# A change to a kernel

A Trainium2 kernel in Tile. Each change is traced through the code before it is run; then its result is given, and at the end why.

## The inputs

From the reference program:

~~~python
kernel_name = 'mk_gnn_resnorm_d1_gnn_r8_220b8f'
_drawn_inputs = setup_inputs
def setup_inputs(seed: int=0):
    np.random.seed(seed)
    _w = jnp.asarray
    def _rec_inputs():
        import jax
        import jax.numpy as jnp
        _gk = jax.random.key(seed)
        x = -0.0005121 + 1.001 * jax.random.normal(jax.random.fold_in(_gk, 1), (6250, 64), jnp.float32)
        _s = jax.random.randint(jax.random.fold_in(_gk, 2), (100000,), 0, 6250, jnp.int32)
        _d = jax.random.randint(jax.random.fold_in(_gk, 3), (100000,), 0, 6250, jnp.int32)
        _loop = jnp.arange(6250, dtype=jnp.int32)
        src = jnp.concatenate([_s, _d, _loop])
        dst = jnp.concatenate([_d, _s, _loop])
        _o = jnp.argsort(dst, stable=True)
        src = src[_o]
        dst = dst[_o]
        edge_attr_64 = -8.16379e-05 + 0.999858 * jax.random.normal(jax.random.fold_in(_gk, 11), (206250, 64), jnp.float32)
        return (x, src, dst, edge_attr_64)
    x, src, dst, edge_attr_64 = _rec_inputs()
    def _L0_gnn_setup():
        import jax, jax.numpy as jnp
        import numpy as np
        N = 6250
        EG = 200000
        IN = 64
        OUT = 64
        H = 4
        D = OUT // H
        key = jax.random.key(seed)
        ks = jax.random.split(key, 12)
        s = 1.0 / np.sqrt(IN)
        return {'x': jax.random.normal(ks[0], (N, IN), jnp.float32), 'edge_attr': jax.random.normal(ks[1], (EG, IN), jnp.float32), 'edge_index': jax.random.randint(ks[2], (2, EG), 0, N, jnp.int32), 'Wq': jax.random.uniform(ks[3], (OUT, IN), jnp.float32, -s, s), 'bq': jax.random.uniform(ks[4], (OUT,), jnp.float32, -s, s), 'Wk': jax.random.uniform(ks[5], (OUT, IN), jnp.float32, -s, s), 'bk': jax.random.uniform(ks[6], (OUT,), jnp.float32, -s, s), 'We': jax.random.uniform(ks[7], (OUT, IN), jnp.float32, -s, s), 'be': jax.random.uniform(ks[8], (OUT,), jnp.float32, -s, s), 'Wv': jax.random.uniform(ks[9], (OUT, IN), jnp.float32, -s, s), 'bv': jax.random.uniform(ks[10], (OUT,), jnp.float32, -s, s)}
    _L0_gnn_all = _L0_gnn_setup()
    _L0_gnn_in = {k: v for k, v in _L0_gnn_all.items() if k in ('Wq', 'bq', 'Wk', 'bk', 'We', 'be', 'Wv', 'bv')}
    del _L0_gnn_all
    return {'x': x, 'src': src, 'dst': dst, 'edge_attr_64': edge_attr_64, 'L0_gnn_Wq': _L0_gnn_in['Wq'], 'L0_gnn_bq': _L0_gnn_in['bq'], 'L0_gnn_Wk': _L0_gnn_in['Wk'], 'L0_gnn_bk': _L0_gnn_in['bk'], 'L0_gnn_We': _L0_gnn_in['We'], 'L0_gnn_be': _L0_gnn_in['be'], 'L0_gnn_Wv': _L0_gnn_in['Wv'], 'L0_gnn_bv': _L0_gnn_in['bv']}
def setup_inputs(seed=0):
    import zlib
    import numpy as np
    out = dict(_drawn_inputs(seed))
    spreads = {}
    factors = {'L0_gnn_bq': 2.919}
    for name, (base, spread) in spreads.items():
        noise = np.random.default_rng([zlib.crc32(name.encode()), seed]).standard_normal(out[name].shape)
        drawn = base * np.exp(spread * noise) if base else spread * noise
        out[name] = jnp.asarray(drawn.astype(out[name].dtype))
    for name, factor in factors.items():
        out[name] = (out[name] * factor).astype(out[name].dtype)
    return out
~~~

## The kernel

This version passes the check below.

~~~python
from contextlib import ExitStack
import concourse.bass as bass
import concourse.tile as tile
from concourse import mybir
from concourse._compat import with_exitstack
F32 = mybir.dt.float32
BF16 = mybir.dt.bfloat16
I32 = mybir.dt.int32
AF = mybir.ActivationFunctionType
OP = mybir.AluOpType
AX = mybir.AxisListType
P = 128
N = 6250
C = 64
H = 4
D = C // H
E = 206250
T = -(-E // P)
G = 8
NG = -(-T // G)
NR2 = -(-NG // 2)
NB = 50
NR = P * NB
HB = P // 2
W = 42
CB = 10
KVB = 6
PAD = N
SPARE = N + 1
TABLES = 4
BIG = N // P
REST = N - BIG * P
def tiles_of(g):
    return min(G, T - g * G)
def layer_norm(nc, pool, acc, p, b):
    mean = pool.tile([P, b], F32, name="mean")[:p]
    nc.vector.tensor_reduce(mean, acc, axis=AX.X, op=OP.add)
    nc.vector.tensor_scalar(mean, mean, 1.0 / C, None, op0=OP.mult)
    nc.vector.tensor_sub(acc, acc, mean[:, :, None].to_broadcast([p, b, C]))
    sq = pool.tile([P, b, C], F32, name="sq")[:p]
    nc.scalar.activation(sq, acc, AF.Square)
    var = pool.tile([P, b], F32, name="var")[:p]
    nc.vector.tensor_reduce(var, sq, axis=AX.X, op=OP.add)
    nc.vector.tensor_scalar(var, var, 1.0 / C, 1e-5, op0=OP.mult, op1=OP.add)
    nc.scalar.activation(var, var, AF.Sqrt)
    nc.vector.reciprocal(var, var)
    nc.vector.tensor_mul(acc, acc, var[:, :, None].to_broadcast([p, b, C]))
@with_exitstack
def tile_gnn(ctx: ExitStack, tc: tile.TileContext, x, xT, wT, bias, beT, weT, eT, src, dst, dst_rows,
             out):
    nc = tc.nc
    consts = ctx.enter_context(tc.tile_pool(name="consts", bufs=1))
    dram = ctx.enter_context(tc.tile_pool(name="dram", bufs=1, space=bass.MemoryType.DRAM))
    ctx.enter_context(tc.manual_schedule())
    kv_tab = dram.tile([NR, 2 * C], F32, name="kv_tab")
    q_tab = dram.tile([NR, C], F32, name="q_tab")
    q3_tab = dram.tile([3, NR, C], BF16, name="q3_tab")
    q_sb = consts.tile([P, NB, C], F32, name="q_sb")
    kv_v = kv_tab.rearrange("(p b) c -> p b c", p=P)
    q_v = q_tab.rearrange("(p b) c -> p b c", p=P)
    q3_v = q3_tab.rearrange("i (p b) c -> i p b c", p=P)
    w_sb = consts.tile([C + 1, 3 * C], F32, name="w_sb")
    nc.sync.dma_start(w_sb[:C, :], wT)
    nc.sync.dma_start(w_sb[C:C + 1, :], bias)
    src_i = consts.tile([P, T], I32, name="src_i")
    dst_i = consts.tile([P, T], I32, name="dst_i")
    kvs = [consts.tile([P, G, 2 * C], F32, name=f"kv{i}") for i in range(KVB)]
    diff = consts.tile([P, P], I32, name="diff")
    nc.gpsimd.iota(diff, pattern=[[1, P]], base=0, channel_multiplier=-1)
    col_i = consts.tile([P, P], I32, name="col_i")
    nc.gpsimd.iota(col_i, pattern=[[1, P]], base=0, channel_multiplier=0)
    row_i = consts.tile([P, 1], I32, name="row_i")
    nc.gpsimd.iota(row_i, pattern=[[0, 1]], base=0, channel_multiplier=1)
    ident = consts.tile([P, P], F32, name="ident")
    ident_b = consts.tile([P, P], BF16, name="ident_b")
    col = consts.tile([P, P], BF16, name="col")
    row = consts.tile([P, 1], F32, name="row")
    roww = consts.tile([P, 1], F32, name="roww")
    ones_b = consts.tile([3, P], BF16, name="ones_b")
    key = consts.tile([P, T], BF16, name="key")
    base = consts.tile([NR2, 2], I32, name="base")
    blocks = consts.tile([NR2, 2, 2], I32, name="blocks")
    key_rows = consts.tile([NR2, 2, G * P], BF16, name="key_rows")
    n_wide = consts.tile([1, 1], I32, name="n_wide")
    we_sb = consts.tile([P, 2 * C], F32, name="we_sb")
    be_p = consts.tile([3, G, C], BF16, name="be_p")
    with tc.tile_pool(name="nodes", bufs=1) as nodes, \
            tc.tile_pool(name="chunks", bufs=2) as chunks, \
            tc.tile_pool(name="npsum", bufs=4, space=bass.MemoryType.PSUM) as npsum:
        xT_sb = nodes.tile([C + 1, NR], F32, name="xT_sb")
        for i in range(NB // CB):
            s = slice(i * CB * P, (i + 1) * CB * P)
            (nc.sync, nc.scalar)[i % 2].dma_start(xT_sb[:C, s], xT[:, s])
        nc.vector.memset(xT_sb[C:C + 1, :], 1.0)
        nc.sync.dma_start(src_i, src)
        rows_i = nodes.tile([NR2, 2, G * P], I32, name="rows_i")
        nc.scalar.dma_start(rows_i, dst_rows)
        be_sb = nodes.tile([1, G, C], F32, name="be_sb")
        for j in range(G):
            nc.scalar.dma_start(be_sb[:, j, :], beT)
        nc.scalar.dma_start(dst_i, dst)
        nc.vector.memset(we_sb, 0.0)
        nc.sync.dma_start(we_sb[:C, :C], weT)
        nc.sync.dma_start(we_sb[C:, C:], weT)
        nc.vector.tensor_scalar(w_sb[:, :C], w_sb[:, :C], 1.0 / D ** 0.5, None, op0=OP.mult)
        nc.vector.tensor_scalar(ident, diff, 0.0, None, op0=OP.is_equal)
        nc.vector.tensor_copy(ident_b, ident)
        nc.vector.tensor_copy(col, col_i)
        nc.vector.tensor_copy(row, row_i)
        ge = nodes.tile([P, 1], F32, name="ge")
        nc.vector.tensor_scalar(ge, row, W - 0.5, None, op0=OP.is_gt)
        nc.vector.scalar_tensor_tensor(roww, ge, -float(W), row, op0=OP.mult, op1=OP.add)
        nc.vector.tensor_scalar(ge, roww, W - 0.5, None, op0=OP.is_gt)
        nc.vector.scalar_tensor_tensor(roww, ge, -float(W), roww, op0=OP.mult, op1=OP.add)
        nc.vector.memset(ones_b, 1.0)
        def edge_bias():
            parts = [nodes.tile([1, G, C], BF16, name=f"be_{i}") for i in range(3)]
            be_r = nodes.tile([1, G, C], F32, name="be_r")
            nc.vector.tensor_copy(parts[0], be_sb)
            nc.vector.tensor_sub(be_r, be_sb, parts[0])
            nc.vector.tensor_copy(parts[1], be_r)
            nc.vector.tensor_sub(be_r, be_r, parts[1])
            nc.vector.tensor_copy(parts[2], be_r)
            for i in range(3):
                nc.scalar.dma_start(be_p[i:i + 1], parts[i])
        def destinations():
            rows_f = nodes.tile([NR2, 2, G * P], F32, name="rows_f")
            nc.vector.tensor_copy(rows_f, rows_i)
            most = nodes.tile([NR2, 2], F32, name="most")
            nc.vector.tensor_reduce(most, rows_f, axis=AX.X, op=OP.max)
            least = nodes.tile([NR2, 2], F32, name="least")
            nc.vector.tensor_reduce(least, rows_f, axis=AX.X, op=OP.min)
            nc.vector.tensor_copy(base, least)
            nc.vector.tensor_sub(most, most, least)
            nc.vector.tensor_scalar(most, most, W - 0.5, None, op0=OP.is_gt)
            wide = nodes.tile([NR2, 1], F32, name="wide")
            nc.vector.tensor_reduce(wide, most, axis=AX.X, op=OP.add)
            one = nodes.tile([NR2, 1], F32, name="one")
            nc.vector.memset(one, 1.0)
            pw = npsum.tile([1, 1], F32, name="ps")
            nc.tensor.matmul(pw, wide, one, start=True, stop=True)
            nc.vector.tensor_copy(n_wide, pw)
            first = nodes.tile([NR2, 2], I32, name="first")
            nc.vector.tensor_scalar(first, base, 6, None, op0=OP.logical_shift_right)
            start = nodes.tile([NR2, 2], F32, name="start")
            nc.vector.tensor_copy(start, first)
            nc.vector.tensor_scalar(start, start, 1.0, None, op0=OP.add)
            up = nodes.tile([NR2, 2], I32, name="up")
            nc.vector.tensor_copy(up, start)
            nc.vector.tensor_scalar(blocks[:, :, 0], up, 1, None, op0=OP.logical_shift_right)
            nc.vector.tensor_scalar(blocks[:, :, 1], first, 1, None, op0=OP.logical_shift_right)
            nc.vector.tensor_tensor(key_rows, rows_f,
                                    least[:, :, None].to_broadcast([NR2, 2, G * P]), op=OP.subtract)
        def keys():
            key_i = nodes.tile([P, T], I32, name="key_i")
            nc.vector.tensor_scalar(key_i, dst_i, P - 1, None, op0=OP.bitwise_and)
            nc.vector.tensor_copy(key, key_i)
        for i in range(NB // CB):
            bs = slice(i * CB, (i + 1) * CB)
            kv_sb = chunks.tile([P, CB, 2 * C], F32, name="kv_sb")
            for b in range(0, CB, 2):
                ps = npsum.tile([P, 2, 3 * C], F32, name="ps")
                for u in range(2):
                    c0 = (i * CB + b + u) * P
                    nc.tensor.matmul(ps[:, u, :], xT_sb[:, c0:c0 + P], w_sb, start=True, stop=True)
                nc.scalar.activation(kv_sb[:, b:b + 2, :], ps[:, :, :2 * C], AF.Copy)
                nc.vector.tensor_copy(q_sb[:, i * CB + b:i * CB + b + 2, :], ps[:, :, 2 * C:])
            nc.sync.dma_start(kv_v[:, bs, :], kv_sb)
            q3 = chunks.tile([P, 3, CB, C], BF16, name="q3")
            rest = chunks.tile([P, CB, C], F32, name="rest")
            nc.scalar.activation(q3[:, 0], q_sb[:, bs, :], AF.Copy)
            nc.vector.tensor_sub(rest, q_sb[:, bs, :], q3[:, 0])
            nc.scalar.activation(q3[:, 1], rest, AF.Copy)
            nc.vector.tensor_sub(q3[:, 2], rest, q3[:, 1])
            for j in range(3):
                nc.sync.dma_start(q3_v[j, :, bs, :], q3[:, j])
            if i == 2:
                destinations()
                edge_bias()
            if i == 3:
                keys()
    def edge_values(pe, et, n):
        nc.tensor.matmul(pe[:, :n, :], ones_b, be_p[:, :n, :], start=True, stop=False,
                         skip_group_check=True)
        for u in range(n // 2):
            nc.tensor.matmul(pe[:, 2 * u:2 * u + 2, :], et[:, u, :], we_sb, start=False,
                             stop=u == n // 2 - 1, skip_group_check=True)
    def gather_kv(g, j):
        t = g * G + j
        nc.gpsimd.indirect_dma_start(
            out=kvs[g % KVB][:, j, :], out_offset=None, in_=kv_tab[:, :],
            in_offset=bass.IndirectOffsetOnAxis(ap=src_i[:, t:t + 1], axis=0))
    for g in range(KVB - 1):
        for j in range(G):
            gather_kv(g, j)
    rv = nc.values_load(n_wide[0:1, 0:1], min_val=0, max_val=NR2 * 2)
    with tc.If(rv == 0) as branch:
        with tc.tile_pool(name="loads", bufs=5) as loads, \
                tc.tile_pool(name="work", bufs=2) as work, \
                tc.tile_pool(name="accp", bufs=1) as accp, \
                tc.tile_pool(name="psum", bufs=2, space=bass.MemoryType.PSUM) as psum:
            ET, QW, TO, OH, PE, PQ, SC, M3, PA = ({} for _ in range(9))
            at = {}
            acc = accp.tile([P, NB, 3, C], F32, name="acc")
            nc.vector.memset(acc, 0.0)
            nc.sync.dma_start(acc[:, :BIG, 0, :], x[:BIG * P, :].rearrange("(b p) c -> p b c", p=P))
            nc.sync.dma_start(acc[:REST, BIG, 0, :], x[BIG * P:, :])
            def values(tile_, g, engine, most):
                if (g // 2, engine) not in at:
                    _, v = nc.values_load_multi_w_load_instructions(
                        tile_[g // 2:g // 2 + 1], engines=[engine], min_val=0, max_val=most)
                    at[g // 2, engine] = v
                return at[g // 2, engine]
            def fetch(g):
                n = tiles_of(g)
                ET[g] = loads.tile([P, G // 2, P], F32, name="et")
                nc.sync.dma_start(ET[g][:, :n // 2, :], eT[:, g * G // 2:g * G // 2 + n // 2, :])
                QW[g] = loads.tile([3 * W, C], BF16, name="qw")
                v = values(base, g, mybir.EngineType.SP, N)[g % 2]
                for i in range(3):
                    nc.sync.dma_start(QW[g][i * W:(i + 1) * W, :], q3_tab[i, bass.ds(v, W), :])
            def gather(g):
                for j in range(tiles_of(g)):
                    gather_kv(g, j)
            def spread(g):
                PB = []
                for b in range(-(-tiles_of(g) // 4)):
                    pb = psum.tile([P, 4, P], F32, name="pb")
                    nc.tensor.matmul(pb, ident_b[:NR2, g // 2:g // 2 + 1].to_broadcast([NR2, P]),
                                     key_rows[:, g % 2, b * 4 * P:(b + 1) * 4 * P],
                                     start=True, stop=True)
                    PB.append(pb)
                return PB
            def edges(g):
                PE[g] = psum.tile([P, G, C], F32, name="pe")
                edge_values(PE[g], ET[g], tiles_of(g))
            def onehot_rows(g, PB, b):
                if b == 0:
                    TO[g] = work.tile([3 * W, G, P], BF16, name="to")
                if b < len(PB):
                    nc.vector.tensor_scalar(TO[g][:, 4 * b:4 * b + 4, :], PB[b][:3 * W],
                                            roww[:3 * W], None, op0=OP.is_equal)
            def onehot_edges(g):
                n = tiles_of(g)
                OH[g] = work.tile([P, G, P], BF16, name="of")
                nc.vector.tensor_tensor(OH[g][:, :n, :], col[:, None, :].to_broadcast([P, n, P]),
                                        key[:, g * G:g * G + n, None].to_broadcast([P, n, P]),
                                        op=OP.is_equal)
            def queries(g):
                PQ[g] = psum.tile([P, G, C], F32, name="pq")
                for j in range(tiles_of(g)):
                    nc.tensor.matmul(PQ[g][:, j, :], TO[g][:, j, :], QW[g], start=True, stop=True)
            def scores(g):
                n = tiles_of(g)
                prod = work.tile([P, G, C], F32, name="prod")
                nc.vector.tensor_mul(prod[:, :n, :], kvs[g % KVB][:, :n, :C], PQ[g][:, :n, :])
                nc.vector.tensor_mul(prod[:, :n, :], prod[:, :n, :], PE[g][:, :n, :])
                SC[g] = work.tile([P, G, H], F32, name="score")
                nc.vector.tensor_reduce(SC[g][:, :n, :],
                                        prod[:, :n, :].rearrange("p g (h d) -> p g h d", h=H),
                                        axis=AX.X, op=OP.add)
                nc.vector.tensor_scalar(SC[g][:, :n, :], SC[g][:, :n, :], -5.0, 5.0,
                                        op0=OP.max, op1=OP.min)
                nc.scalar.activation(SC[g][:, :n, :], SC[g][:, :n, :], AF.Exp)
            def message(g):
                n = tiles_of(g)
                M3[g] = work.tile([P, G, 3, C], BF16, name="msg3")
                msg = work.tile([P, G, C], F32, name="msg")
                nc.vector.tensor_mul(msg[:, :n, :].rearrange("p g (h d) -> p g h d", h=H),
                                     kvs[g % KVB][:, :n, C:].rearrange("p g (h d) -> p g h d", h=H),
                                     SC[g][:, :n, :, None].to_broadcast([P, n, H, D]))
                nc.scalar.activation(M3[g][:, :n, 0, :], msg[:, :n, :], AF.Copy)
                return msg
            def message_rest(g, msg):
                n = tiles_of(g)
                nc.vector.tensor_sub(msg[:, :n, :], msg[:, :n, :], M3[g][:, :n, 0, :])
                nc.scalar.activation(M3[g][:, :n, 1, :], msg[:, :n, :], AF.Copy)
            def message_last(g, msg):
                n = tiles_of(g)
                nc.vector.tensor_sub(M3[g][:, :n, 2, :], msg[:, :n, :], M3[g][:, :n, 1, :])
            def sums(g):
                n = tiles_of(g)
                PA[g] = psum.tile([P, 3, C], F32, name="pa")
                for j in range(n):
                    nc.tensor.matmul(PA[g], OH[g][:, j, :], M3[g][:, j], start=j == 0, stop=j == n - 1)
            def add(g):
                v = values(blocks.rearrange("r a b -> r (a b)"), g, mybir.EngineType.DVE, NB - 1)
                for i in range(2):
                    s = slice(i * HB, (i + 1) * HB)
                    b = bass.ds(v[g % 2 * 2 + i], 1)
                    nc.vector.tensor_add(acc[s, b], acc[s, b], PA[g][s, None])
            for g in range(4):
                fetch(g)
            PB = spread(0)
            edges(0)
            onehot_rows(0, PB, 0)
            onehot_rows(0, PB, 1)
            onehot_edges(0)
            for g in range(NG + 1):
                more = g + 1 < NG
                if g + 4 < NG:
                    fetch(g + 4)
                if g < NG:
                    queries(g)
                if g:
                    sums(g - 1)
                if more:
                    PB = spread(g + 1)
                    edges(g + 1)
                if g < NG:
                    scores(g)
                    if more:
                        onehot_rows(g + 1, PB, 0)
                    msg = message(g)
                    if g + KVB - 1 < NG:
                        gather(g + KVB - 1)
                    if more:
                        onehot_rows(g + 1, PB, 1)
                    message_rest(g, msg)
                    if more:
                        onehot_edges(g + 1)
                    message_last(g, msg)
                if g:
                    add(g - 1)
            B = BIG + 1
            y = accp.tile([P, B, C], F32, name="y")
            nc.vector.tensor_add(y, acc[:, :B, 0], acc[:, :B, 1])
            nc.vector.tensor_add(y, y, acc[:, :B, 2])
            layer_norm(nc, accp, y, P, B)
            nc.sync.dma_start(out[:BIG * P, :].rearrange("(b p) c -> p b c", p=P), y[:, :BIG, :])
            nc.sync.dma_start(out[BIG * P:, :], y[:REST, BIG, :])
    with branch.Else():
        sums = [dram.tile([NR, C], F32, name=f"sums{i}") for i in range(TABLES)]
        with tc.tile_pool(name="gconsts", bufs=1) as gc, \
                tc.tile_pool(name="gloads", bufs=3) as loads, \
                tc.tile_pool(name="ggath", bufs=4) as gath, \
                tc.tile_pool(name="gwork", bufs=2) as work, \
                tc.tile_pool(name="gpsum", bufs=2, space=bass.MemoryType.PSUM) as psum:
            zeros = gc.tile([P, NB * C], F32, name="zeros")
            nc.vector.memset(zeros, 0.0)
            for s in sums:
                nc.scalar.dma_start(s.rearrange("(p n) c -> p (n c)", p=P), zeros)
            nc.sync.dma_start(q_v, q_sb)
            upto = gc.tile([P, P], F32, name="upto")
            nc.vector.tensor_scalar(upto, diff, 0.0, None, op0=OP.is_le)
            spare = gc.tile([P, 1], F32, name="spare")
            nc.vector.tensor_scalar(spare, row, float(SPARE), None, op0=OP.add)
            dst_f = gc.tile([P, T], F32, name="dst_f")
            nc.vector.tensor_copy(dst_f, dst_i)
            dst_s = gc.tile([P, T], F32, name="dst_s")
            nc.vector.tensor_scalar(dst_s, dst_f, spare, None, op0=OP.subtract)
            ET, Q, AGG, IDX = {}, {}, {}, {}
            def load(g):
                n = tiles_of(g) // 2
                ET[g] = loads.tile([P, G // 2, P], F32, name="get")
                nc.sync.dma_start(ET[g][:, :n, :], eT[:, g * G // 2:g * G // 2 + n, :])
            def gather(g, j):
                if j == 0:
                    Q[g] = gath.tile([P, G, C], F32, name="gq")
                t = g * G + j
                if g >= KVB - 1:
                    gather_kv(g, j)
                nc.gpsimd.indirect_dma_start(
                    out=Q[g][:, j, :], out_offset=None, in_=q_tab[:, :],
                    in_offset=bass.IndirectOffsetOnAxis(ap=dst_i[:, t:t + 1], axis=0))
            def scatter(g, j):
                nc.gpsimd.indirect_dma_start(
                    out=sums[(g * G + j) % TABLES][:, :],
                    out_offset=bass.IndirectOffsetOnAxis(ap=IDX[g][:, j:j + 1], axis=0),
                    in_=AGG[g][:, j, :], in_offset=None, compute_op=OP.add)
            def compute(g):
                n = tiles_of(g)
                t0 = g * G
                same = work.tile([P, G, P], F32, name="same")
                count = work.tile([P, G], F32, name="count")
                for b in range(n // 4):
                    pb = psum.tile([P, 4, P], F32, name="gpb")
                    for i in range(4):
                        t = t0 + 4 * b + i
                        nc.tensor.transpose(pb[:, i, :], dst_f[:, t:t + 1].to_broadcast([P, P]), ident)
                    for i in range(4):
                        j = 4 * b + i
                        nc.vector.scalar_tensor_tensor(
                            same[:, j, :], pb[:, i, :], dst_f[:, t0 + j:t0 + j + 1], upto,
                            op0=OP.is_equal, op1=OP.mult, accum_out=count[:, j:j + 1])
                rows = work.tile([P, G], F32, name="rows")
                nc.vector.scalar_tensor_tensor(rows[:, :n], count[:, :n], 1.0, dst_s[:, t0:t0 + n],
                                               op0=OP.is_equal, op1=OP.mult)
                IDX[g] = work.tile([P, G], I32, name="idx", bufs=3)
                nc.vector.tensor_scalar(IDX[g][:, :n], rows[:, :n], spare, None, op0=OP.add)
                pe = psum.tile([P, G, C], F32, name="gpe")
                edge_values(pe, ET[g], n)
                prod = work.tile([P, G, C], F32, name="gprod")
                nc.vector.tensor_mul(prod[:, :n, :], kvs[g % KVB][:, :n, :C], Q[g][:, :n, :])
                nc.vector.tensor_mul(prod[:, :n, :], prod[:, :n, :], pe[:, :n, :])
                score = work.tile([P, G, H], F32, name="gscore")
                nc.vector.tensor_reduce(score[:, :n, :],
                                        prod[:, :n, :].rearrange("p g (h d) -> p g h d", h=H),
                                        axis=AX.X, op=OP.add)
                nc.vector.tensor_scalar(score[:, :n, :], score[:, :n, :], -5.0, 5.0,
                                        op0=OP.max, op1=OP.min)
                nc.scalar.activation(score[:, :n, :], score[:, :n, :], AF.Exp)
                AGG[g] = work.tile([P, G, C], F32, name="agg", bufs=3)
                msg = work.tile([P, G, C], F32, name="gmsg")
                nc.vector.tensor_mul(msg[:, :n, :].rearrange("p g (h d) -> p g h d", h=H),
                                     kvs[g % KVB][:, :n, C:].rearrange("p g (h d) -> p g h d", h=H),
                                     score[:, :n, :, None].to_broadcast([P, n, H, D]))
                pa = psum.tile([P, G, C], F32, name="gpa")
                for j in range(n):
                    nc.tensor.matmul(pa[:, j, :], same[:, j, :], msg[:, j, :], start=True, stop=True)
                nc.scalar.activation(AGG[g][:, :n, :], pa[:, :n, :], AF.Copy)
            for g in range(2):
                load(g)
                for j in range(tiles_of(g)):
                    gather(g, j)
            for g in range(NG + 1):
                if g + 2 < NG:
                    load(g + 2)
                if g < NG:
                    compute(g)
                for j in range(G):
                    if g + 2 < NG and j < tiles_of(g + 2):
                        gather(g + 2, j)
                    if g and j < tiles_of(g - 1):
                        scatter(g - 1, j)
        with tc.tile_pool(name="last", bufs=1) as last:
            B = BIG + 1
            def both(move, side, ap):
                move(side[:, :BIG, :], ap[:P * BIG, :].rearrange("(p n) c -> p n c", p=P))
                move(side[:REST, BIG, :], ap[P * BIG:N, :])
            acc = last.tile([P, B, C], F32, name="gacc")
            nc.vector.memset(acc[:, BIG, :], 0.0)
            both(nc.sync.dma_start, acc, x)
            for i, s in enumerate(sums):
                part = last.tile([P, B, C], F32, name="part", bufs=2)
                nc.vector.memset(part[:, BIG, :], 0.0)
                both((nc.sync, nc.scalar)[i % 2].dma_start, part, s)
                nc.vector.tensor_add(acc, acc, part)
            layer_norm(nc, last, acc, P, B)
            nc.sync.dma_start(out[:P * BIG, :].rearrange("(p n) c -> p n c", p=P), acc[:, :BIG, :])
            nc.sync.dma_start(out[P * BIG:N, :], acc[:REST, BIG, :])
def kernel(x, src, dst, edge_attr_64, L0_gnn_Wq, L0_gnn_bq, L0_gnn_Wk, L0_gnn_bk,
           L0_gnn_We, L0_gnn_be, L0_gnn_Wv, L0_gnn_bv):
    import numpy as np
    import concourse.bacc as bacc
    from concourse.bass_utils import run_bass_kernel_spmd
    def padded(a, n, value=0):
        a = np.asarray(a)
        return np.concatenate([a, np.full((n - a.shape[0], *a.shape[1:]), value, a.dtype)])
    def whole(a):
        return np.ascontiguousarray(np.asarray(a))
    x = whole(x)
    edges = padded(edge_attr_64, P * T).reshape(T // 2, 2, P, C)
    arrays = {
        "in_x": x,
        "in_xT": whole(padded(x, NR).reshape(P, NB, C).transpose(2, 1, 0)).reshape(C, NR),
        "in_wT": whole(np.concatenate([np.asarray(w).T for w in (L0_gnn_Wk, L0_gnn_Wv, L0_gnn_Wq)], 1)),
        "in_bias": np.concatenate([np.asarray(b) for b in (L0_gnn_bk, L0_gnn_bv, L0_gnn_bq)])[None],
        "in_be": whole(L0_gnn_be)[None],
        "in_weT": whole(np.asarray(L0_gnn_We).T),
        "in_eT": whole(edges.transpose(1, 3, 0, 2)).reshape(P, T // 2, P),
        "in_src": whole(padded(src, P * T).reshape(T, P).T),
        "in_dst": whole(padded(dst, P * T, PAD).reshape(T, P).T),
        "in_dst_rows": padded(dst, NR2 * 2 * G * P, PAD).reshape(NR2, 2, G * P),
    }
    nc = bacc.Bacc("TRN2", target_bir_lowering=False, num_devices=1)
    args = [nc.dram_tensor(n, a.shape, mybir.dt.from_np(a.dtype), kind="ExternalInput").ap()
            for n, a in arrays.items()]
    args.append(nc.dram_tensor("out", (N, C), F32, kind="ExternalOutput").ap())
    with tile.TileContext(nc) as tc:
        tile_gnn(tc, *args)
    return run_bass_kernel_spmd(nc, [arrays], core_ids=[0]).results[0]["out"]
~~~

## The check

Each version is built for the chip and then run in the instruction-level simulator with its race detector on. The run must end, and the outputs must be finite and agree with the reference within bounds. A version can fail by a data race, a semaphore race, a deadlock, NaN or inf, wrong values, a read of memory that it has not written, or a refusal by the build. The simulator fills memory that was never written with NaN and refuses most reads of bytes that still belong to an earlier tile. Tile gives a tile its slot at its first write; tiles of one tag take their slots in the order in which the code first writes them, while other ready work may be reordered; a deadlock over slots is found when the kernel is built.

## Change 1, to the kernel above

~~~diff
--- before.py
+++ after.py
@@ -18,7 +18,7 @@
 T = -(-E // P)
 G = 8
 NG = -(-T // G)
-NR2 = -(-NG // 2)
+NR2 = 112
 NB = 50
 NR = P * NB
 HB = P // 2
@@ -73,7 +73,6 @@
     nc.gpsimd.iota(row_i, pattern=[[0, 1]], base=0, channel_multiplier=1)
     ident = consts.tile([P, P], F32, name="ident")
     ident_b = consts.tile([P, P], BF16, name="ident_b")
-    col = consts.tile([P, P], BF16, name="col")
     row = consts.tile([P, 1], F32, name="row")
     roww = consts.tile([P, 1], F32, name="roww")
     ones_b = consts.tile([3, P], BF16, name="ones_b")
@@ -84,28 +83,31 @@
     n_wide = consts.tile([1, 1], I32, name="n_wide")
     we_sb = consts.tile([P, 2 * C], F32, name="we_sb")
     be_p = consts.tile([3, G, C], BF16, name="be_p")
+    acc = consts.tile([P, NB, 3, C], F32, name="acc")
     with tc.tile_pool(name="nodes", bufs=1) as nodes, \
             tc.tile_pool(name="chunks", bufs=2) as chunks, \
             tc.tile_pool(name="npsum", bufs=4, space=bass.MemoryType.PSUM) as npsum:
         xT_sb = nodes.tile([C + 1, NR], F32, name="xT_sb")
+        rows_i = nodes.tile([NR2, 2, G * P], I32, name="rows_i")
         for i in range(NB // CB):
             s = slice(i * CB * P, (i + 1) * CB * P)
-            (nc.sync, nc.scalar)[i % 2].dma_start(xT_sb[:C, s], xT[:, s])
+            (nc.scalar, nc.sync)[i % 2].dma_start(xT_sb[:C, s], xT[:, s])
+            if i == 2:
+                nc.sync.dma_start(rows_i, dst_rows)
+        nc.scalar.dma_start(src_i, src)
+        nc.sync.dma_start(dst_i, dst)
+        be_sb = nodes.tile([3, C], F32, name="be_sb")
+        nc.sync.dma_start(be_sb, beT.to_broadcast([3, C]))
         nc.vector.memset(xT_sb[C:C + 1, :], 1.0)
-        nc.sync.dma_start(src_i, src)
-        rows_i = nodes.tile([NR2, 2, G * P], I32, name="rows_i")
-        nc.scalar.dma_start(rows_i, dst_rows)
-        be_sb = nodes.tile([1, G, C], F32, name="be_sb")
-        for j in range(G):
-            nc.scalar.dma_start(be_sb[:, j, :], beT)
-        nc.scalar.dma_start(dst_i, dst)
         nc.vector.memset(we_sb, 0.0)
         nc.sync.dma_start(we_sb[:C, :C], weT)
         nc.sync.dma_start(we_sb[C:, C:], weT)
+        nc.vector.memset(acc, 0.0)
+        nc.sync.dma_start(acc[:, :BIG, 0, :], x[:BIG * P, :].rearrange("(b p) c -> p b c", p=P))
+        nc.sync.dma_start(acc[:REST, BIG, 0, :], x[BIG * P:, :])
         nc.vector.tensor_scalar(w_sb[:, :C], w_sb[:, :C], 1.0 / D ** 0.5, None, op0=OP.mult)
         nc.vector.tensor_scalar(ident, diff, 0.0, None, op0=OP.is_equal)
         nc.vector.tensor_copy(ident_b, ident)
-        nc.vector.tensor_copy(col, col_i)
         nc.vector.tensor_copy(row, row_i)
         ge = nodes.tile([P, 1], F32, name="ge")
         nc.vector.tensor_scalar(ge, row, W - 0.5, None, op0=OP.is_gt)
@@ -114,15 +116,17 @@
         nc.vector.scalar_tensor_tensor(roww, ge, -float(W), roww, op0=OP.mult, op1=OP.add)
         nc.vector.memset(ones_b, 1.0)
         def edge_bias():
-            parts = [nodes.tile([1, G, C], BF16, name=f"be_{i}") for i in range(3)]
-            be_r = nodes.tile([1, G, C], F32, name="be_r")
-            nc.vector.tensor_copy(parts[0], be_sb)
-            nc.vector.tensor_sub(be_r, be_sb, parts[0])
-            nc.vector.tensor_copy(parts[1], be_r)
-            nc.vector.tensor_sub(be_r, be_r, parts[1])
-            nc.vector.tensor_copy(parts[2], be_r)
+            part = nodes.tile([3, C], BF16, name="part")
+            mask = nodes.tile([3, 1], F32, name="mask")
+            cut = nodes.tile([3, C], F32, name="cut")
+            nc.vector.memset(cut, 0.0)
             for i in range(3):
-                nc.scalar.dma_start(be_p[i:i + 1], parts[i])
+                nc.vector.tensor_copy(part, be_sb)
+                nc.vector.tensor_scalar(mask, row[:3], float(i), None, op0=OP.is_equal)
+                nc.vector.scalar_tensor_tensor(cut, part, mask, cut, op0=OP.mult, op1=OP.add)
+                if i < 2:
+                    nc.vector.tensor_sub(be_sb, be_sb, part)
+            nc.vector.tensor_copy(be_p, cut[:, None, :].to_broadcast([3, G, C]))
         def destinations():
             rows_f = nodes.tile([NR2, 2, G * P], F32, name="rows_f")
             nc.vector.tensor_copy(rows_f, rows_i)
@@ -198,13 +202,12 @@
         with tc.tile_pool(name="loads", bufs=5) as loads, \
                 tc.tile_pool(name="work", bufs=2) as work, \
                 tc.tile_pool(name="accp", bufs=1) as accp, \
+                tc.tile_pool(name="fixed", bufs=1, space=bass.MemoryType.PSUM) as fixed, \
                 tc.tile_pool(name="psum", bufs=2, space=bass.MemoryType.PSUM) as psum:
-            ET, QW, TO, OH, PE, PQ, SC, M3, PA = ({} for _ in range(9))
+            ET, QW, TO, OH, PE, PQ, M3, PA = ({} for _ in range(8))
             at = {}
-            acc = accp.tile([P, NB, 3, C], F32, name="acc")
-            nc.vector.memset(acc, 0.0)
-            nc.sync.dma_start(acc[:, :BIG, 0, :], x[:BIG * P, :].rearrange("(b p) c -> p b c", p=P))
-            nc.sync.dma_start(acc[:REST, BIG, 0, :], x[BIG * P:, :])
+            col = fixed.tile([P, P], F32, name="col")
+            nc.vector.tensor_copy(col, col_i)
             def values(tile_, g, engine, most):
                 if (g // 2, engine) not in at:
                     _, v = nc.values_load_multi_w_load_instructions(
@@ -255,20 +258,20 @@
                 prod = work.tile([P, G, C], F32, name="prod")
                 nc.vector.tensor_mul(prod[:, :n, :], kvs[g % KVB][:, :n, :C], PQ[g][:, :n, :])
                 nc.vector.tensor_mul(prod[:, :n, :], prod[:, :n, :], PE[g][:, :n, :])
-                SC[g] = work.tile([P, G, H], F32, name="score")
-                nc.vector.tensor_reduce(SC[g][:, :n, :],
-                                        prod[:, :n, :].rearrange("p g (h d) -> p g h d", h=H),
+                PA[g] = psum.tile([P, 4, C], F32, name="pa")
+                score = PA[g][:, 3, :G * H].rearrange("p (g h) -> p g h", h=H)[:, :n, :]
+                nc.vector.tensor_reduce(score, prod[:, :n, :].rearrange("p g (h d) -> p g h d", h=H),
                                         axis=AX.X, op=OP.add)
-                nc.vector.tensor_scalar(SC[g][:, :n, :], SC[g][:, :n, :], -5.0, 5.0,
-                                        op0=OP.max, op1=OP.min)
-                nc.scalar.activation(SC[g][:, :n, :], SC[g][:, :n, :], AF.Exp)
-            def message(g):
+                nc.vector.tensor_scalar(score, score, -5.0, 5.0, op0=OP.max, op1=OP.min)
+                nc.scalar.activation(score, score, AF.Exp)
+                return score
+            def message(g, score):
                 n = tiles_of(g)
                 M3[g] = work.tile([P, G, 3, C], BF16, name="msg3")
-                msg = work.tile([P, G, C], F32, name="msg")
+                msg = PQ[g]
                 nc.vector.tensor_mul(msg[:, :n, :].rearrange("p g (h d) -> p g h d", h=H),
                                      kvs[g % KVB][:, :n, C:].rearrange("p g (h d) -> p g h d", h=H),
-                                     SC[g][:, :n, :, None].to_broadcast([P, n, H, D]))
+                                     score[:, :, :, None].to_broadcast([P, n, H, D]))
                 nc.scalar.activation(M3[g][:, :n, 0, :], msg[:, :n, :], AF.Copy)
                 return msg
             def message_rest(g, msg):
@@ -280,15 +283,14 @@
                 nc.vector.tensor_sub(M3[g][:, :n, 2, :], msg[:, :n, :], M3[g][:, :n, 1, :])
             def sums(g):
                 n = tiles_of(g)
-                PA[g] = psum.tile([P, 3, C], F32, name="pa")
                 for j in range(n):
-                    nc.tensor.matmul(PA[g], OH[g][:, j, :], M3[g][:, j], start=j == 0, stop=j == n - 1)
+                    nc.tensor.matmul(PA[g][:, :3], OH[g][:, j, :], M3[g][:, j], start=j == 0, stop=j == n - 1)
             def add(g):
                 v = values(blocks.rearrange("r a b -> r (a b)"), g, mybir.EngineType.DVE, NB - 1)
                 for i in range(2):
                     s = slice(i * HB, (i + 1) * HB)
                     b = bass.ds(v[g % 2 * 2 + i], 1)
-                    nc.vector.tensor_add(acc[s, b], acc[s, b], PA[g][s, None])
+                    nc.vector.tensor_add(acc[s, b], acc[s, b], PA[g][s, None, :3])
             for g in range(4):
                 fetch(g)
             PB = spread(0)
@@ -308,10 +310,10 @@
                     PB = spread(g + 1)
                     edges(g + 1)
                 if g < NG:
-                    scores(g)
+                    score = scores(g)
                     if more:
                         onehot_rows(g + 1, PB, 0)
-                    msg = message(g)
+                    msg = message(g, score)
                     if g + KVB - 1 < NG:
                         gather(g + KVB - 1)
                     if more:
~~~

### Trace

1. Diff inventory.
- `NR2 = 112` replaces a value of 101; it touches `base`, `blocks`, `key_rows`, `rows_i`, `rows_f`, `in_dst_rows` and the K of `spread`.
- The bf16 SBUF tile `col` goes, and `acc` moves into `consts`.
- Prologue DMAs change queue and order. `be_sb` becomes `[3, C]` by a broadcast load. The `acc` memset and the two `x` loads move to the prologue.
- `edge_bias` is rebuilt on three partitions with `part`, `mask` and `cut`.
- A PSUM pool `fixed` (bufs=1) appears, holding `col` `[P, P]` F32.
- `score` moves into `PA[g][:, 3]`, with tag `pa` now `[P, 4, C]`. `msg` becomes `PQ[g]`. `sums` and `add` use the slice `:3`.
- The loop passes `score` to `message`.

2. `NR2`: T = ceil(206250/128) = 1612 and NG = ceil(1612/8) = 202, so rows 0 to 100 are used and 101 to 111 are padding. `padded(dst, NR2 * 2 * G * P, PAD)` fills them with 6250. There `most - least` is 0, so they add nothing to `n_wide`, and `key_rows` is 0. `spread` takes `ident_b[:NR2, g // 2:g // 2 + 1]`, a one-hot over 112 partitions, whose other rows contribute 0 times a finite number. `blocks` for padding: 6250 >> 6 = 97, giving 49 and 48, inside `NB - 1`. No value read uses rows above 100. This place is sound.

3. Who writes `be_p`? `be_sb` holds the bias on three partitions; a DMA source may repeat. Trip i=0: `part` = bf16(b), mask is 1 on partition 0, and `cut` row 0 = part, with `be_sb` reduced by it. Trip i=1: the rest rounded lands on row 1. Trip i=2: the last part lands on row 2, with no further subtraction. `cut` was zeroed first. `row` is written before `edge_bias` is called at i == 2 of the chunk loop. The copy to bf16 is exact, so the three rows match the former parts. `scalar_tensor_tensor(cut, part, mask, cut)` works in place at equal addresses, with every operand starting at partition 0.

4. `acc` in `consts`: 50*3*64*4 = 38400 bytes. The memset covers everything, then two loads write plane 0; Tile tracks the overlap with the memset. Prologue space: `consts` comes to about 100.5 KB, `nodes` about 49 KB and `chunks` 2*(5120+3840+2560) = 23040, near 173 KB against about 208 KiB. The main branch adds about 10.9 KB, 18.4 KB and 25 KB and fits. The Else branch adds about 64 KB and also fits. In Else, the name `acc` is rebound only after the first branch has been traced. SBUF raises nothing.

5. Are the new PSUM operands legal? `tensor_copy(col, col_i)` writes 4-byte elements. `onehot_edges` reads `col` from PSUM and `key` from SBUF, one PSUM tensor; values 0 to 127 are exact. `message` has `kvs` in SBUF and `score` in PSUM, with its output in `PQ[g]`. `message_rest` and `message_last` each read `msg` from PSUM and `M3` from SBUF. In `scores` the products read one PSUM tensor each; the reduce, clamp and Exp work on F32 in PSUM. The PSUM page of the Trainium skill allows VectorE one PSUM tensor input, and every instruction keeps to that.

6. Does `sums` destroy `score`? `PA[g]` is 4*64*4 = 1024 bytes, and score uses columns 192 to 223. `sums(g)` runs in trip g+1 after `message(g)`; its start at j == 0 clears bits over the bank, not data, and overwrites columns 0 to 191. TensorE's first write must wait for accesses to that bank by other engines, which Tile's bank tracking orders. Trip 0: `scores(0)` takes pa slot 0. Trip 1: `sums(0)`, then `scores(1)` takes slot 1, then `add(0)`. Trip 2: `sums(1)`, and `scores(2)` needs slot 0, last read by `add(0)` in trip 1, which stands earlier on VectorE. The last trip, g = 202, runs only `sums(201)` and `add(201)`. No cycle forms.

7. Does the longer life of `PQ[g]` close a cycle? Its last use is `message_last(g)` in trip g. `queries(g+2)` takes the same slot and comes two trips later in the code. For g = 201, n = 4, all reads stop at `:n`, and `queries` wrote j = 0 to 3. The multiply overwrites `PQ` after `prod` has read it, in order. This holds.

8. Do the main branch's PSUM tiles fit? `psum` has bufs=2 and four tags:
- `pb`: 4*128*4 = 2048 bytes, one bank, two slots, 2 banks.
- `pe`: 8*64*4 = 2048 bytes, 2 banks.
- `pq`: 2048 bytes, 2 banks.
- `pa`: 1024 bytes. A PSUM tile is padded to one bank, so this is 2 banks.

That is already 8 banks, 16384 bytes per partition. `fixed` adds `col`: 128*4 = 512 bytes, padded to 2048, one more bank. The sum is 18432 bytes, 9 banks, while the PSUM page of the Trainium skill gives 8 banks of 2 KiB per partition.

9. Could something make room? `npsum` (4 banks) closes before the branch. `fixed` and `psum` are opened in the same `with` and stay open together. `col` is read by `onehot_edges(g + 1)` in every trip, so its life covers all the others. All four tags in `psum` remain; moving the scores and messages into `pa` and `pq` removed SBUF tags (`score`, `msg`), not PSUM ones. Without padding the raw bytes would be 3*2*2048 + 2*1024 + 512 = 14848 and would fit, with the two `pa` slots sharing a bank. Padding to whole banks rules that packing out. The check of the former version agrees: its 768-byte `pa` with padding gave exactly 8 banks and left none spare.

10. The remaining places. The Else branch uses `gpb`, `gpe` and `gpa`, two each, 6 banks. `src_i` and `dst_i` are loaded before `gather_kv` and `keys` in code order. `PA[g][s, None, :3]` has shape [64, 1, 3, 64], equal to `acc[s, b]`. Nothing further appears.

11. Weighing: numerics, ordering and operand rules close. The one fault is the ninth PSUM bank, demanded by `fixed.tile([P, P], F32, name="col")` beside four double-buffered tags. It does not depend on any schedule and is met at allocation, before any simulation. The forecast is that the build refuses the kernel for lack of PSUM space; the remaining doubt is whether the allocator really pads the half-bank `pa` slots.

Verdict before the run: the build refuses it (chance of passing: 10 in 100).

### Result

The version was refused by the build.

~~~text
ValueError: Not enough space for pool "psum" with 16 kb per partition, max_allocated=0 in MemoryType.PSUM. There was 7 banks left
  Pool allocated at kernel.py:206
  line 473, in kernel: tile_gnn(tc, *args)
~~~

## Trying a fix

Step 8 found it: `fixed` takes one bank for `col`, hence "7 banks left", and pool "psum" asks for 8, its "16 kb". One slot must go. `pq` can spare it, since `message_last(g)` precedes `queries(g + 1)` in the code; `pb`, `pe` and `pa` overlap their successors.

~~~diff
--- before.py
+++ after.py
@@ -251,5 +251,5 @@
                                         op=OP.is_equal)
             def queries(g):
-                PQ[g] = psum.tile([P, G, C], F32, name="pq")
+                PQ[g] = psum.tile([P, G, C], F32, name="pq", bufs=1)
                 for j in range(tiles_of(g)):
                     nc.tensor.matmul(PQ[g][:, j, :], TO[g][:, j, :], QW[g], start=True, stop=True)
~~~

The pool now needs 2 + 2 + 1 + 2 = 7 banks beside the one of `fixed`. `queries(g + 1)` waits for `message_last(g)`, and what that needs from TensorE, `spread(g + 1)` included through `onehot_rows(g + 1)` ahead of it on VectorE, stands before `queries(g + 1)` on TensorE, so no slot cycle forms; `sums(g)` right after `queries(g + 1)` needs `M3[g]` from `message_last(g)` anyway. The remaining risk is a fault hidden until now in the PSUM scores and messages or in the moved prologue, which no run has reached; a pass is likelier than not. Chance of passing: 84 in 100.

The patched version passed the check.

The run confirms that the build places all PSUM pools, that no slot deadlock forms and that the values hold in the simulator; the patched version was not run on a chip. The patch cures the shortage. It gives up the second `pq` slot, so `queries(g + 1)` can no longer overlap the messages of trip g. Making `fixed` an SBUF pool would also free a bank, at the price of `col` in PSUM.

## Why change 1 failed

A PSUM tile is padded to a whole bank, and the PSUM page of the Trainium skill gives 8 banks of 2 KiB per partition, so what counts is the slots of all the pools open at once. The kernel before the change had the same four double-buffered tags and fitted because its `col` was a BF16 tile in SBUF.

The trace in hindsight. The forecast of the build refusal was right. Steps 8 and 9 decided it. The doubt left in step 11, whether the half-bank `pa` slots are really padded, is settled: the raw tiles of `psum` come to 14336 bytes, less than the message asks for. Step 9 is slightly off where it has `onehot_edges(g + 1)` read `col` in every trip: trips 201 and 202 do not call it. The count does not rest on that, since both pools are open together. The ordering and numeric closings of steps 3 and 6 could not be tested in the refused version; the patched version ran with those lines unchanged and passed. Step 7 describes two `pq` slots. With one, the reuse moves from `queries(g + 2)` to `queries(g + 1)`, which still follows `message_last(g)` in the code.

To carry over. When a change adds a tile to PSUM, as by moving an operand there from SBUF, count whole banks over all PSUM pools open at once, as tags times bufs with each tile rounded up to a bank. A kernel that already fills 8 banks has no room for even a 512-byte tile with a slot of its own, unless a bank is freed, for example by taking a slot from a tag whose last use precedes its next first write in the code.
